# A change to a kernel

A Trainium2 kernel in raw Bass. Each change is traced through the code before it is run; then its result is given, and at the end why.

## The inputs

From the reference program:

~~~python
kernel_name = 'mk_sandwich_d1_jaxref_r4_e963f2'
_drawn_inputs = setup_inputs
def setup_inputs(seed: int=0):
    np.random.seed(seed)
    _w = jnp.asarray
    def _L0_attn_setup():
        import jax, jax.numpy as jnp
        import numpy as np
        NUM_HEADS = 32
        HIDDEN = 512
        HEAD_DIM = HIDDEN // NUM_HEADS
        BATCH = 2
        SEQ = 512
        STD = 0.02
        def _split_heads(x):
            b, s, _ = x.shape
            return x.reshape(b, s, NUM_HEADS, HEAD_DIM).transpose(0, 2, 1, 3)
        key = jax.random.key(seed)
        ks = jax.random.split(key, 9)
        def w(k):
            return jax.random.normal(k, (HIDDEN, HIDDEN), dtype=jnp.float32) * STD
        return {'hidden_states': jax.random.normal(ks[0], (BATCH, SEQ, HIDDEN), dtype=jnp.float32), 'Wq': w(ks[1]), 'bq': jnp.zeros((HIDDEN,), jnp.float32), 'Wk': w(ks[2]), 'bk': jnp.zeros((HIDDEN,), jnp.float32), 'Wv': w(ks[3]), 'bv': jnp.zeros((HIDDEN,), jnp.float32), 'Wo': w(ks[4]), 'bo': jnp.zeros((HIDDEN,), jnp.float32)}
    _L0_attn_in = _L0_attn_setup()
    def _L0_ffn_setup():
        import jax, jax.numpy as jnp
        import numpy as np
        B, S, H, I = (1, 64, 512, 1536)
        def _quantized_matmul(x, w, scale):
            wq = w.astype(jnp.float8_e4m3fn).astype(x.dtype)
            y = jnp.einsum('bsi,io->bso', x, wq)
            return y * scale
        key = jax.random.key(seed)
        ks = jax.random.split(key, 7)
        return {'x': jax.random.normal(ks[0], (B, S, H), dtype=jnp.float32), 'gate_w': jax.random.normal(ks[1], (H, I), dtype=jnp.float32) * 0.02, 'up_w': jax.random.normal(ks[2], (H, I), dtype=jnp.float32) * 0.02, 'down_w': jax.random.normal(ks[3], (I, H), dtype=jnp.float32) * 0.02, 'gate_scale': jax.random.uniform(ks[4], (I,), dtype=jnp.float32, minval=0.5, maxval=1.5), 'up_scale': jax.random.uniform(ks[5], (I,), dtype=jnp.float32, minval=0.5, maxval=1.5), 'down_scale': jax.random.uniform(ks[6], (H,), dtype=jnp.float32, minval=0.5, maxval=1.5)}
    _L0_ffn_in = _L0_ffn_setup()
    _d = {'L0_attn_hidden_states': _L0_attn_in['hidden_states'], 'L0_attn_Wq': _L0_attn_in['Wq'], 'L0_attn_bq': _L0_attn_in['bq'], 'L0_attn_Wk': _L0_attn_in['Wk'], 'L0_attn_bk': _L0_attn_in['bk'], 'L0_attn_Wv': _L0_attn_in['Wv'], 'L0_attn_bv': _L0_attn_in['bv'], 'L0_attn_Wo': _L0_attn_in['Wo'], 'L0_attn_bo': _L0_attn_in['bo'], 'L0_ffn_gate_w': _L0_ffn_in['gate_w'], 'L0_ffn_up_w': _L0_ffn_in['up_w'], 'L0_ffn_down_w': _L0_ffn_in['down_w'], 'L0_ffn_gate_scale': _L0_ffn_in['gate_scale'], 'L0_ffn_up_scale': _L0_ffn_in['up_scale'], 'L0_ffn_down_scale': _L0_ffn_in['down_scale']}
    _x0 = _d['L0_attn_hidden_states']
    _d['L0_attn_hidden_states'] = jax.random.normal(jax.random.fold_in(jax.random.key(seed), 1), (8, 512, 512), dtype=_x0.dtype)
    del _x0
    return _d
def setup_inputs(seed=0):
    import zlib
    import numpy as np
    out = dict(_drawn_inputs(seed))
    spreads = {'L0_attn_bq': (0.0, 0.8),
     'L0_attn_bk': (0.0, 0.8),
     'L0_attn_bv': (0.0, 0.1),
     'L0_attn_bo': (0.0, 0.1)}
    factors = {'L0_attn_Wq': 2.875, 'L0_attn_Wk': 2.825}
    for name, (base, spread) in spreads.items():
        noise = np.random.default_rng([zlib.crc32(name.encode()), seed]).standard_normal(out[name].shape)
        drawn = base * np.exp(spread * noise) if base else spread * noise
        out[name] = jnp.asarray(drawn.astype(out[name].dtype))
    for name, factor in factors.items():
        out[name] = (out[name] * factor).astype(out[name].dtype)
    return out
~~~

## The kernel

This version passes the check below. Parts that the changes do not touch are left out, as marked.

~~~python
from contextlib import ExitStack
import concourse.bass as bass
from concourse import mybir
F32 = mybir.dt.float32
F32R = mybir.dt.float32r
F16 = mybir.dt.float16
BF16 = mybir.dt.bfloat16
I32 = mybir.dt.int32
ALU = mybir.AluOpType
ACT = mybir.ActivationFunctionType
AX = mybir.AxisListType
P = 128
NH = 32
D = 16
GH = 4
EPS = 1e-5
SETS = 4
LEAD = 28
RING = 3
UNIT = 4096.0
IDENT, SUMS, STACKS_CLEAR, ONES, CONSTS = 2, 5, 7, 8, 8
# ... lines 22 to 29 left out
def sums(dve, n, T, width, stats, mean, spread, varpe, stat_done, step_done, half=0.5):
# ... lines 31 to 34 left out
def spreads(dve, n, T, width, stats, mean, spread, varpe, stat_done, step_done, half=0.5):
# ... lines 36 to 42 left out
def layer(nc, x, Wq, bq, Wk, bk, Wv, bv, Wo, bo, gate_w, up_w, down_w, gate_s, up_s, down_s, out):
    with ExitStack() as ctx:
        B, S, H = x.shape
        middle = nc.dram_tensor("middle_rows", [B + 1, S, H], F32, kind="Internal").ap()
        ident = ctx.enter_context(nc.sbuf_tensor("ident", [P, P], F32))
# ... lines 48 to 53 left out
def ffn_tiles(nc, ctx, B, S, H, I):
    T = S // P
    KC = H // P
    F = I // P
    sb = lambda name, shape, dt=F32: ctx.enter_context(nc.sbuf_tensor(name, shape, dt))
    ps = lambda name, shape: ctx.enter_context(nc.psum_tensor(name, shape, F32))
    sem = lambda name: ctx.enter_context(nc.semaphore(name))
# ... lines 61 to 75 left out
    f.xT_l = sb("xT_low_ffn", [P, 2, KC, S], F16)
# ... lines 77 to 84 left out
    f.w_in = {n: sem(f"{n}_weights_in") for n in ("gate", "up", "down")}
# ... lines 86 to 95 left out
def attention_pass(nc, ctx, block, ident, x, Wq, bq, Wk, bk, Wv, bv, Wo, bo, ffn_weights, ffn_scales, middle):
    B, S, H = x.shape
    T = S // P
    KC = H // P
    G = NH // GH
    O = G // 2
    STEPS = G * T
    turns = ExitStack()
    sb = lambda name, shape, dt=F32: turns.enter_context(nc.sbuf_tensor(name, shape, dt))
    keep = lambda name, shape, dt=F32: ctx.enter_context(nc.sbuf_tensor(name, shape, dt, side="right"))
    ps = lambda name, shape: turns.enter_context(nc.psum_tensor(name, shape, F32))
    sem = lambda name: ctx.enter_context(nc.semaphore(name))
# ... lines 108 to 113 stand in the diff
    x_rows = sb("x_rows", [P, T, H])
    x_res = keep("x_residual", [P, 2, H])
    y = keep("y", [P, T, H])
    xT_h = sb("xT_high", [P, KC, S], F32R)
# ... lines 118 to 124 stand in the diff
    zeros = sb("zeros", [32, 2, S], F16)
    ones = sb("ones", [P, P], F32R)
    v_one = sb("v_around_ones", [P, 2, T, NH // 2, 3, D])
    q_st = sb("q_stack", [P, SETS * 2, S], F16)
    k_st = sb("k_stack", [P, SETS * 2, S], F16)
    probs = sb("probs", [P, 2, GH, S])
    cT_h = keep("ctxT_high", [P, O, S], F32R)
    cT_l = keep("ctxT_low", [P, O, S], F32R)
    ctx_raw = keep("ctx_raw", [P, 2, S])
    ctx_odd = keep("ctx_odd_groups", [P, S])
    den = keep("denominators", [P, 2, S])
    rec = keep("reciprocals", [P, S])
    two = keep("two", [P, 1])
    maxima = sb("maxima", [P, 2, GH * T])
    max_part = sb("max_parts", [GH * T, 2, PARTS, P], F16)
    norms = {n: {k: keep(f"{k}_{n}", s) for k, s in (("stats", [P, T, 6]), ("mean", [P, T]), ("spread", [P, 3, T]),
                                                   ("varpe", [P, T]), ("rstd", [P, T]), ("offset", [P, T]))} for n in ("in", "out")}
    rot = [ps(f"maxima_scores{i}", [P, S]) for i in range(RING)]
    work = [ps(f"scores{i}", [P, S]) for i in range(RING)]
    cps = ps("contexts", [P, S])
    side = ps("side", [P, S])
    w_in = {n: sem(f"w{n}_in") for n in "qkvo"}
    b_in = sem("biases_in")
    w_split = sem("w_split")
    w_high = sem("w_high")
# ... lines 150 to 163 stand in the diff
    res_in = [sem(f"x_residual_in{i}") for i in range(2)]
    ln_stat = {n: sem(f"ln_{n}_stat") for n in ("in", "out")}
    ln_step = {n: sem(f"ln_{n}_step") for n in ("in", "out")}
# ... lines 167 to 170 left out
    side_free = sem("side_free")
# ... lines 172 to 175 left out
    qk_h = sem("qk_high_ready")
    qk_high = sem("qk_high_rounded")
    qk_l = sem("qk_low_ready")
    stack_in = [sem(f"stack_in{i}") for i in range(SETS)]
# ... lines 180 to 195 left out
    c_norm = sem("ctx_normalised")
    c_l = sem("ctx_low_ready")
    yn_ready = sem("y_normalised")
# ... lines 199 to 204 stand in the diff
        g, k = divmod(i, GH * T)
        return "s", g, k // (2 * T) * 2 + 1 - k % 2, k // 2 % T
    def rot_start(lo, hi):
        for i in range(lo, hi):
# ... lines 209 to 211 left out
    def rot_step(b, n):
        lo = LEAD + n * T
        out = [(maximum(i % MAXIMA), b + i // MAXIMA) for i in range(lo, lo + T) if b + i // MAXIMA < B]
        if lo % (GH * T) == 0:
            later, g = divmod(lo // (GH * T) - 1, G)
# ... lines 217 to 224 left out
    rot_at = {e: p for p, e in enumerate(rot_order)}
    def probs_free(s):
        return PROBS0 + s - RING + 1
    ahead = [("q", 0), ("k", 0), ("q", 1), ("k", 1), ("v", 0), ("v", 1), ("v", 2)]
# ... lines 229 to 236 left out
    NEXT = 17
    side_ends = {n: (what, i) for n, (what, i, _, last) in side_steps.items() if last == KC}
    in_turn = [i for n, i in sorted(side_ends.items()) if n < NEXT and n]
    before_turn = [i for n, i in sorted(side_ends.items()) if n >= NEXT] + [side_ends[0]]
    side_order = [(i, 0) for i in ahead + [side_ends[0]]] + [(i, 0) for i in in_turn if i[0] != "o"]
    side_order += [(i, n) for n in range(1, B) for i in before_turn + in_turn]
# ... lines 243 to 250 stand in the diff
        if b == 0 and n == 0:
            lo = 0
        return (what, i, lo, hi, later) if ((what, i), later) in side_at else (None, 0, 0, 0, 0)
    def side_end(b, n):
        item = side_ends.get(n)
# ... lines 256 to 266 stand in the diff
        for g in (2 * i - 2, 2 * i - 1):
            if g >= 0:
                engine.wait_ge(stack_in[g % SETS], filled(n, g))
            elif n > 0:
                engine.wait_ge(stack_in[g % SETS], filled(n - 1, g + G))
    def slots(g):
        s = g % SETS
        return slice(s * 2, s * 2 + 2)
# ... lines 275 to 277 left out
    I = gate_w.shape[1]
    gate_d = nc.dram_tensor("gate_rounded", [H, I], F16, kind="Internal").ap()
    up_d = nc.dram_tensor("up_rounded", [H, I], F16, kind="Internal").ap()
    down_d = nc.dram_tensor("down_rounded", [I, H], F16, kind="Internal").ap()
    w_raws, w_magic = (shift[:], factor[:, 1, :].bitcast(F32)), shift_bits[:].bitcast(F32)
    w_out = factor[:, 0, 0:H // 2].bitcast(F16)
    jobs = [(w[c * P:c * P + P, q * H:q * H + H], d[c * P:c * P + P, q * H:q * H + H])
# ... lines 285 to 301 left out
    DOWN_PARTS = 4
    shared = Shared()
    shared.ffn, shared.minus_half, shared.XS = ffn, minus_half, XS
    shared.side_free, shared.side_items = side_free, SIDES + T
# ... lines 306 to 308 left out
    def _(sp):
        def load_weight(n, W, slot):
            dst = probs[:, slot]
            if n == "o":
                v = W.rearrange("(o e j d) n -> j e d o n", o=O, e=2, j=GH)
                for j in range(GH):
                    for e in range(2):
                        lo = 32 * j + D * e
                        sp.dma_start(dst[lo:lo + D, :, :], v[j, e]).then_inc(w_in[n], 16)
            else:
                sp.dma_start(dst, W.rearrange("(c p) n -> p c n", p=P)).then_inc(w_in[n], 16)
# ... lines 320 to 355 stand in the diff
                sp.dma_start(q_st[3 + 4 * r:P:64, slots(g), :], max_part[:, g % 2, r, :]).then_inc(m_in[g % 2], 16)
        def send_rows(n, t):
            sp.wait_ge(r_ready, (n - 1) * T + t + 1)
# ... lines 359 to 363 left out
        def denominators_even(k):
# ... lines 365 to 368 left out
            for j in range(GH):
                lo = 2 * D * j
                sp.dma_start(den[lo:lo + D, slot, :], ctx_raw[lo + D:lo + 2 * D, slot, :]).then_inc(den_even, 16)
        def contexts_together(k):
            slot = k % O % 2
            sp.wait_ge(c1_out, k + 1)
            for j in range(GH):
                lo = 2 * D * j
                sp.dma_start(den[lo + D:lo + 2 * D, slot, :], ctx_odd[lo:lo + D, :]).then_inc(den_odd, 16)
            sp.wait_ge(den_even, (k + 1) * GH * 16)
# ... lines 379 to 389 stand in the diff
        load_raw(1)
        sp.wait_ge(rot_full, rot_at[("x", T - 1), 0] + 1)
        load_x(1)
        max_rows(0, 0)
        def turn(b, last):
            for n in range(STEPS):
                if n % T == 0:
                    later, g = divmod(n // T + SETS - 1, G)
                    if b + later < B:
                        if b * STEPS + n:
                            sp.wait_ge(st_full, GH * (b * STEPS + n))
# ... lines 401 to 421 stand in the diff
                if j is not None:
                    sp.wait_ge(quant, j + 1)
                    sp.dma_start(jobs[j][1], w_out).then_inc(quant_out, 16)
                    if j + 2 < len(jobs):
                        load_raw(j + 2)
                if n == 14 and last:
                    sp.wait_ge(side_free, side_at[("k", KC - 1), b] + 1)
                    sp.wait_ge(rot_free, rot_at[("x", T - 1), b] + 1)
# ... lines 430 to 435 stand in the diff
                    sp.dma_start(ffn.ds_rows[:], down_s.partition_broadcast(P)).then_inc(ffn.s_in, 16)
                if last and 15 <= n < 15 + 2 * KC:
                    name, c = ("gate", "up")[(n - 15) // KC], (n - 15) % KC
                    rows, dst = ((gate_d, ffn.gate_q), (up_d, ffn.up_q))[(n - 15) // KC]
                    sp.dma_start(dst[:, c, :], rows[c * P:c * P + P, :]).then_inc(ffn.w_in[name], 16)
                if last and 23 <= n < 23 + DOWN_PARTS:
                    part = ffn.F // DOWN_PARTS
                    blocks = slice((n - 23) * part, (n - 23) * part + part)
                    sp.dma_start(ffn.down_in[:, blocks, :], down_d.rearrange("(f p) h -> p f h", p=P)[:, blocks, :]).then_inc(ffn.w_in["down"], 16)
# ... lines 445 to 450 left out
        contexts_together(B * O - 1)
# ... lines 452 to 461 left out
    def _(pool):
        def inverse_std(name, n):
# ... lines 464 to 467 left out
            pool.tensor_tensor(a["offset"][:], a["mean"][:], a["rstd"][:], ALU.mult).then_inc(ln_offset[name], 1)
        pool.memset(ident[:], 0.0).then_inc(const_a, 1)
        pool.wait_ge(const_a, 1)
# ... lines 471 to 474 left out
        pool.memset(ones[:].bitcast(F32), 1.0).then_inc(const_a, 1)
        pool.memset(q_st[:], -UNIT).then_inc(const_a, 1)
        pool.memset(zeros[:], 0.0).then_inc(const_a, 1)
        pool.memset(v_one[:], 1.0).then_inc(const_a, 1)
        pool.wait_ge(const_a, 3)
        inverse_std("in", 0)
        def times_reciprocal(k, o):
            pool.wait_ge(den_rec, k + 1)
            pool.tensor_tensor(den[:, o % 2, :], den[:, o % 2, :], rec[:], ALU.mult).then_inc(den_one, 1)
        def normalise(k, o, last_use):
# ... lines 485 to 488 left out
            pool.tensor_tensor(den[:, o % 2, :], den[:, o % 2, :], rec[:], ALU.mult).then_inc(den_fine, 1)
            pool.wait_ge(den_fine, k + 1)
            pool.tensor_tensor(cT_h[:, o, :], ctx_raw[:, o % 2, :], den[:, o % 2, :], ALU.mult).then_inc(c_h, 1)
            pool.wait_ge(c_h, k + 1)
            pool.tensor_tensor(ctx_raw[:, o % 2, :], ctx_raw[:, o % 2, :], den[:, o % 2, :], ALU.mult).then_inc(c_norm, 1)
            pool.wait_ge(c_norm, k + 1)
            pool.tensor_tensor(cT_l[:, o, :], ctx_raw[:, o % 2, :], cT_h[:, o, :].bitcast(F32), ALU.subtract).then_inc(c_l, 1)
        def weight_sum(j):
            pool.wait_ge(magic, j + 1)
            w_raw = w_raws[j % 2]
            pool.tensor_tensor(w_raw, w_raw, w_magic, ALU.add).then_inc(summed, 1)
            pool.wait_ge(summed, j + 1)
            pool.tensor_tensor(w_raw, w_raw, w_magic, ALU.subtract).then_inc(rounded, 1)
        def weight_round(j):
            pool.wait_ge(big, j + 1)
            pool.tensor_tensor(w_magic, w_magic, w_magic, ALU.subtract).then_inc(not_number, 1)
            pool.wait_ge(not_number, j + 1)
            if j:
                pool.wait_ge(quant_out, j * 16)
            pool.tensor_tensor(w_out, w_raws[j % 2], w_magic, ALU.add).then_inc(quant, 1)
        def add_residual(n, t):
# ... lines 510 to 527 stand in the diff
            refilled(pool, n, item[1])
# ... lines 529 to 534 stand in the diff
                if before and before[0][0] in "qk":
                    parts(before[1], before[0])
                if n == 2 and b:
# ... lines 538 to 540 left out
                if n == 5 and not last:
# ... lines 542 to 544 left out
                if n == 16:
                    normalise(b * O, 0, side_at[("o", T - 1), b] + 1 if b else None)
# ... lines 547 to 549 left out
                    times_reciprocal(b * O + 1, 1)
                if n == 21:
                    normalise(b * O + 1, 1, None)
# ... lines 553 to 564 stand in the diff
                    weight_sum(j)
                j = job_at(ROUND_AT, b, n)
                if j is not None:
                    weight_round(j)
                if last and n == 27:
# ... lines 570 to 578 left out
    @block.scalar
    def _(act):
        act.sem_inc(p_full, PROBS0)
# ... lines 582 to 598 stand in the diff
        def side_high(n, item, at):
            what, i = item
            if what not in "qk":
                return
# ... lines 603 to 615 stand in the diff
            act.copy(xT_h[:, :, t * P:t * P + P], rot[p % RING][:].rearrange("p (c t) -> p c t", c=KC)).then_inc(xTh, 1)
        def normalise(name, rows, done, n, t):
            act.wait_ge(ln_offset[name], n + 1)
            act.activation(rows[:, t, :], rows[:, t, :], ACT.Identity, bias=norms[name]["offset"][:, t:t + 1],
                           scale=norms[name]["rstd"][:, t:t + 1]).then_inc(done, 1)
        def contexts_even(b, o):
# ... lines 622 to 624 left out
            act.copy(ctx_raw[:, o % 2, :], cps[:]).then_inc(c0_out, 1)
        def contexts_odd(k):
# ... lines 627 to 630 left out
            act.copy(ctx_odd[:], cps[:]).then_inc(c1_out, 1)
# ... lines 632 to 637 left out
        def invert_back(k):
            act.wait_ge(den_ln, k + 1)
            act.activation(rec[:], rec[:], ACT.Exp, scale=-1.0).then_inc(den_rec, 1)
# ... lines 641 to 657 stand in the diff
        side_high(0, ("q", 1), side_at[("q", 1), 0])
        side_high(0, ("k", 1), side_at[("k", 1), 0])
        weight_high("o")
        act.wait_ge(const_a, CONSTS)
        def turn(b, last):
            for n in range(STEPS):
                g, c = divmod(n, T)
                before = side_end(b, n - 1)
                if XT0 <= n < XT0 + T and not last:
# ... lines 667 to 674 stand in the diff
                    act.activation(probs[:, n % 2, j, :], work[(b * (GH * STEPS) + GH * n + j) % RING][:], ACT.Exp, scale=float(D) ** -0.5).then_inc(p_full, 1)
                    if j == 1 and inverted >= 0:
                        invert(inverted, inverted % O)
                    if j == 1 and refined >= 0:
                        refine(refined, refined % O)
                    if j == 3 and inverted >= 0:
                        invert_back(inverted)
# ... lines 682 to 685 left out
                if n in (6, 7, 8, 9) and not last:
# ... lines 687 to 706 left out
    def _(dve):
        dve.wait_ge(const_a, 2)
# ... lines 709 to 711 left out
        def weight_low(n):
            i = "qkvo".index(n)
            for c in range(KC):
                dve.wait_ge(w_high, i * KC + c + 1)
                src, high, dst = probs[:, i % 2, c, :], w_h[n][:, c, :].bitcast(F32), w_l[n][:, c, :]
                if n in "qk":
                    src = src.rearrange("p (a u e d) -> p a e d u", u=2, e=2, d=D)
                    high, dst = (a.rearrange("p (a e d u) -> p a e d u", u=2, e=2, d=D) for a in (high, dst))
                last = dve.tensor_tensor(dst, src, high, ALU.subtract)
            last.then_inc(w_split, 1)
        def stats(name, rows, t):
            dve.bn_stats(norms[name]["stats"][:, t, :], rows[:, t, :]).then_inc(ln_stat[name], 1)
        def moments(name, n, parts=(sums, spreads)):
            a = norms[name]
            for part in parts:
                part(dve, n, T, H, a["stats"], a["mean"], a["spread"], a["varpe"], ln_stat[name], ln_step[name], -0.5)
        def normalise(name, rows, done, n, t):
            if t == 0:
                dve.wait_ge(ln_rstd[name], n + 1)
            dve.tensor_scalar(rows[:, t, :], rows[:, t, :], norms[name]["mean"][:, t:t + 1],
                              norms[name]["rstd"][:, t:t + 1], ALU.add, ALU.mult).then_inc(done, 1)
        def take(n, item):
            what, i = item
            at = side_at[item, n]
            bank = START_BANKS[at % 3] if n == 0 and item in ahead else side
            if what == "v":
                dve.wait_ge(side_full, at + 1)
                for e in range(2):
                    dst = v_one[:, n % 2, i, :, 2 * e, :].rearrange("p (a j) d -> p a j d", j=GH)
                    src, bias = (a.rearrange("p (a e j d) -> p e a j d", e=2, j=GH, d=D)[:, e] for a in (bank[:], bv_rows[:]))
# ... lines 742 to 753 stand in the diff
                dve.wait_ge(rows_out, (n - 1) * T * 16)
            dve.tensor_tensor(y[:, t, :], (ffn.acc[:, t, :] if n == B else side[:]), bo_rows[:], ALU.add).then_inc(side_free, 1)
        def reduce_maxima(n, item):
            p = rot_at[item, n]
            bank = rot[p % RING]
            if item[0] == "s":
                _, g, j, qc = item
                at = j % 2 * 2 * T + j // 2 * T + qc
                dve.wait_ge(rot_full, p + 1)
                dve.tensor_reduce(maxima[:, g % 2, at:at + 1], bank[:], AX.X, ALU.max).then_inc(rot_free, 1)
            elif item[0] == "x":
                toks = slice(item[1] * P, item[1] * P + P)
                dve.wait_ge(xTh, n * T + item[1] + 1)
                dve.tensor_tensor(xT_l[:, :, toks], bank[:].rearrange("p (c t) -> p c t", c=KC),
                                  xT_h[:, :, toks].bitcast(F32), ALU.subtract).then_inc(rot_free, 1)
            elif item[0] == "f":
                toks = slice(item[1] * P, item[1] * P + P)
                dve.wait_ge(ffn.xTh, item[1] + 1)
                dve.scalar_tensor_tensor(ffn.xT_l[:, 0, :, toks], bank[:].rearrange("p (c t) -> p c t", c=KC), XS,
                                         ffn.xT_h[:, 0, :, toks], ALU.mult, ALU.subtract).then_inc(rot_free, 1)
            else:
                g = item[1]
                rows = bank[0:GH * T, 0:P]
                dve.wait_ge(rot_full, p + 1)
                dve.wait_ge(m_in[g % 2], MAX0 + (n * (G // 2) + g // 2) * MAXROWS)
                dve.tensor_scalar(max_part[:, g % 2, 0, :], rows, 1.0 / UNIT, None, ALU.mult).then_inc(max_step, 1)
                dve.wait_ge(max_step, n * G + g + 1)
# ... lines 781 to 799 stand in the diff
        moments("in", 0)
        for t in range(T):
            normalise("in", x_rows, xn_ready, 0, t)
# ... lines 803 to 820 stand in the diff
        take(0, ("v", 1))
        reductions(10, 16)
        take(0, ("v", 2))
        reductions(16, LEAD)
        dve.wait_ge(const_a, CONSTS)
        def first_rows():
# ... lines 827 to 830 left out
            aggregate(dve, 0, T, H, a["stats"], a["mean"], a["spread"], a["varpe"], ffn.ln_stat["in"], ffn.ln_step["in"])
            dve.wait_ge(ffn.s_in, 48)
            dve.tensor_scalar(ffn.gs[:], ffn.gs_in[:], 1.0 / XS, None, ALU.mult).then_inc(ffn.s_ready, 1)
            dve.tensor_scalar(ffn.us[:], ffn.us_in[:], 1.0 / XS, None, ALU.mult).then_inc(ffn.s_ready, 1)
        def turn(b, last):
            for n in range(STEPS):
# ... lines 837 to 840 left out
                if last and n == 27:
                    dve.wait_ge(ffn.ln_rstd["in"], 1)
                    for t in range(T):
                        dve.tensor_scalar(ffn.x_rows[:, t, :], ffn.x_rows[:, t, :], ffn.norms["in"]["mean"][:, t:t + 1],
                                          ffn.norms["in"]["rstd"][:, t:t + 1], ALU.subtract, ALU.mult).then_inc(ffn.xn_ready, 1)
                k = -1
                for item, of in items:
# ... lines 848 to 853 left out
                    if k == 1 and before and before[0][0] == "o":
                        dve.wait_ge(side_free, side_at[before] + 1)
# ... lines 856 to 865 left out
                if last and n >= STEPS - DOWN_PARTS:
                    part, i = ffn.F // DOWN_PARTS, n - STEPS + DOWN_PARTS
# ... lines 868 to 893 left out
    def _(pe):
        pe.sem_inc(pv_done, PV0)
        pe.wait_ge(const_a, IDENT)
        def product(out, left, right, first, last):
            for i, (a, c) in enumerate(((0, 0), (1, 0), (0, 1))):
                mm = pe.matmul(out, left[a], right[c], start=first and i == 0, stop=last and i == 2)
            return mm
        def side_piece(at, n, item, c):
            what, i = item
            starts = n == 0 and item in ahead
            bank = START_BANKS[at % 3] if starts else side
# ... lines 905 to 910 left out
            if what in "qk":
                mm = product(bank[:], (w_h[what][:, c, toks], w_l[what][:, c, toks]),
                             (xT_h[:, c, :], xT_l[:, c, :]), c == 0, c == KC - 1)
            elif what == "v":
                mm = product(bank[:], (xT_h[:, c, toks], xT_l[:, c, toks]),
                             (w_h["v"][:, c, :], w_l["v"][:, c, :]), c == 0, c == KC - 1)
            else:
                if c == 0:
                    pe.wait_ge(c_l, n * O)
                mm = product(ffn.acc[:, i, :] if n == B else side[:], (cT_h[:, c, toks], cT_l[:, c, toks]),
# ... lines 921 to 923 left out
        def rot_item(n, item):
            p = rot_at[item, n]
            bank = rot[p % RING]
            if p >= RING:
                pe.wait_ge(rot_free, p - RING + 1)
            if item[0] == "s":
                _, g, j, qc = item
                if j == 1 and qc == 0:
                    pe.wait_ge(stack_in[g % SETS], filled(n, g))
                s = (g % SETS) * 2 + j // 2
                half = slice(64 * (j % 2), 64 * (j % 2) + 64)
                mm = pe.matmul(bank[:], q_st[half, s, qc * P:qc * P + P], k_st[half, s, :], start=True, stop=True)
            elif item[0] in "xf":
                rows = x_rows if item[0] == "x" else ffn.x_rows
                if item[0] == "x":
                    pe.wait_ge(xn_ready, n * T + item[1] + 1)
                else:
                    pe.wait_ge(ffn.xn_ready, item[1] + 1)
                for c in range(KC):
                    mm = pe.transpose(bank[:, c * P:c * P + P], rows[:, item[1], c * P:c * P + P], ident[:])
            else:
                g = item[1]
                pe.wait_ge(rot_free, rot_at[maximum((g + 1) * GH * T - 1), n] + 1)
                mm = pe.transpose(bank[0:GH * T, 0:P], maxima[:, g % 2, :], ident[:])
            mm.then_inc(rot_full, 1)
        def score(b, n, j):
# ... lines 950 to 954 left out
            s = (g % SETS) * 2 + j // 2
            half = slice(64 * (j % 2), 64 * (j % 2) + 64)
            mm = pe.matmul(work[i % RING][:], k_st[half, s, c * P:c * P + P], q_st[half, s, :], start=True, stop=True)
            mm.then_inc(st_full, 1)
        def contexts(b, n):
            g, c = divmod(n, T)
            pe.wait_ge(p_full, PROBS0 + (b * STEPS + n + 1) * GH)
            if g == 0:
                pe.wait_ge(side_free, side_at[("v", c), b] + 1)
# ... lines 964 to 968 left out
            for j in range(GH):
                pair = slice(g % 2, g % 2 + 2)
# ... lines 971 to 981 stand in the diff
            for c in range(KC):
                side_piece(side_at[(what, i), 0], 0, (what, i), c)
        def maxima_products(lo, hi):
# ... lines 985 to 998 stand in the diff
        maxima_products(0, 5)
        whole("v", 0)
# ... lines 1001 to 1005 left out
        pe.wait_ge(side_free, side_at[("v", 1), 0] + 1)
        pe.wait_ge(o_low, KC)
        pe.wait_ge(const_a, CONSTS)
        def turn(b, last):
            for n in range(STEPS):
                items = rot_step(b, n)
                what, i, lo, hi, later = side_step(b, n)
                if items and items[0][0][0] == "x":
                    rot_item(items[0][1], items[0][0])
# ... lines 1015 to 1039 left out
def ffn_pass(nc, ctx, block, shared, ident, middle, out):
    B, S, H = out.shape
    T = S // P
    KC = H // P
    XS = shared.XS
    f = shared.ffn
    F = f.F
    gate_q, up_q, down_q, gs, us, ds_rows = f.gate_q, f.up_q, f.down_q, f.gs, f.us, f.ds_rows
    x_rows, x_res, y, xT_h, xT_l, gate, fuse, fuse_h, fuse_l = f.x_rows, f.x_res, f.y, f.xT_h, f.xT_l, f.gate, f.fuse, f.fuse_h, f.fuse_l
    norms, ring, acc = f.norms, f.ring, f.acc
    f_down_ready = f.down_ready
    w_in, s_ready, x_in, ln_stat, ln_step, ln_rstd, xn_ready, xTh = f.w_in, f.s_ready, f.x_in, f.ln_stat, f.ln_step, f.ln_rstd, f.xn_ready, f.xTh
    TURN = F - 2
    sem = lambda name: ctx.enter_context(nc.semaphore(name))
# ... lines 1054 to 1202 left out
    def _(pe):
        def transposes(n, half):
# ... lines 1205 to 1207 left out
            for c in (2 * half, 2 * half + 1):
                for t in range(T):
                    mm = pe.transpose(ring[:, half, c % 2, t * P:t * P + P], x_rows[:, t, c * P:c * P + P], ident[:])
                mm.then_inc(xT_full, 1)
        def gate_up(b, f, first):
# ... lines 1213 to 1223 left out
            for w, weight in enumerate((gate_q, up_q)):
                for c in range(KC):
                    for i, part in enumerate((xT_h, xT_l)):
                        mm = pe.matmul(ring[:, f % 2, w, :], weight[:, c, f * P:f * P + P], part[:, b % 2, c, :],
                                       start=(c == 0 and i == 0), stop=(c == KC - 1 and i == 1))
                mm.then_inc(gu_full, 1)
        def down(b, f, first):
# ... lines 1231 to 1236 left out
            for t in range(T):
                toks = slice(t * P, t * P + P)
                for i, part in enumerate((fuse_h, fuse_l)):
                    mm = pe.matmul(acc[:, t, :], part[:, f % 2, toks], down_q[:, f, :],
# ... lines 1241 to 1276 left out
~~~

## The check

Each version is built for the chip and then run in the instruction-level simulator with its race detector on. The run must end, and the outputs must be finite and agree with the reference within bounds. A version can fail by a data race, a semaphore race, a deadlock, NaN or inf, wrong values, a read of memory that it has not written, or a refusal by the build. The simulator fills memory that was never written with NaN and refuses most reads of bytes that still belong to an earlier tile.

## Change 1, to the kernel above

~~~diff
--- before.py
+++ after.py
@@ -108,6 +108,11 @@
     w_h = {n: (keep if n == "o" else sb)(f"w{n}_high", [P, KC, H], F32R) for n in "qkvo"}
     w_l = {n: (keep if n == "o" else sb)(f"w{n}_low", [P, KC, H], F32R) for n in "qkvo"}
     b_qk = keep("bias_qk", [P, 2, O])
+    b_raw = keep("bias_qk_unscaled", [P, 2, O])
+    sizes = keep("channel_squares", [P, 2, O])
+    s_shift = keep("channel_shift_small", [P, O])
+    s_steps = keep("channel_shift_steps", [P, O], I32)
+    s_qk = keep("channel_factors_qk", [P, 2, O], I32)
     bv_rows = sb("bias_v_rows", [P, H])
     bo_rows = keep("bias_o_rows", [P, H])
     minus_half = keep("minus_half", [P, T])
@@ -118,7 +123,6 @@
     xT_l = sb("xT_low", [P, KC, S], F32R)
     qkT = sb("qkT", [P, 4, S], F16)
     qk_sum = sb("qk_sum", [P, S])
-    b_row, b_turned = y[0:1, 0:2, :], y[0:1, 2:4, :]
     shift = sb("channel_shift", [P, H])
     shift_bits = sb("channel_shift_bits", [P, H], I32)
     factor = sb("channel_factors", [P, 2, H], I32)
@@ -150,14 +154,9 @@
     b_rows_in = sem("bias_qk_rows_in")
     squared = sem("squares_ready")
     sizes_full = sem("channel_squares_summed")
-    b_squared = sem("bias_squares_ready")
-    q_size_out = sem("channel_squares_q_copied")
     k_clear = sem("k_stack_cleared")
     o_low = sem("wo_low_ready")
     factor_step = sem("channel_factor_step")
-    b_scaled = sem("bias_rows_scaled")
-    q_scaled = sem("wq_scaled")
-    k_scaled = sem("wk_scaled")
     units_in = sem("stack_units_in")
     const_a = sem("constants_made")
     x_in = sem("x_in")
@@ -199,6 +198,7 @@
     r_ready = sem("row_sum_ready")
     rows_out = sem("rows_out")
     PROBS0, PV0, MAX0 = 3, 2, 16
+    FACTORS = 7
     MAXIMA = NH * T
     XT0 = 13
     def maximum(i):
@@ -243,8 +243,6 @@
     side_at = {e: p for p, e in enumerate(side_order)}
     SIDES = len(side_order)
     START_BANKS = (side, cps, work[2])
-    b_square = xT_l[0:1, 0:2, :]
-    q_size = ctx_raw[:, 0, :]
     def side_step(b, n):
         what, i, lo, hi = side_steps.get(n, (None, 0, 0, 0))
         later = b + of_next(n)
@@ -256,11 +254,8 @@
         return (item, b + of_next(n)) if item and (item, b + of_next(n)) in side_at else None
     def of_next(n):
         return 1 if n >= NEXT else 0
-    FIRST_QK = 4
-    def in_turn(n, item):
-        return n > 0 or item not in ahead
     def qk_number(n, item):
-        return (n * O + item[1]) * 2 + "qk".index(item[0]) - FIRST_QK
+        return (n * O + item[1]) * 2 + "qk".index(item[0])
     def filled(n, g):
         return (n * (G // SETS) + g // SETS + 1) * FILL
     def refilled(engine, n, i):
@@ -320,36 +315,40 @@
         def load_x(n):
             sp.dma_start(x_rows[:], x[n % B].rearrange("(t p) h -> p t h", p=P)).then_inc(x_in, 16)
         load_x(0)
-        for i, bias in enumerate((bq, bk)):
-            sp.dma_start(b_row[:, i, :], bias.rearrange("(a n) -> a n", a=1)).then_inc(b_rows_in, 16)
         load_weight("q", Wq, 0)
         load_weight("k", Wk, 1)
+        for i, bias in enumerate((bq, bk)):
+            turned = bias.rearrange("(o g u w) -> g u w o", g=2, u=2, w=2 * D)
+            for g in range(2):
+                for u in range(2):
+                    lo = 64 * g
+                    sp.dma_start(b_raw[lo + u:lo + 64:2, i, :], turned[g, u], allow_slow_non_contiguous=True).then_inc(b_rows_in, 16)
         sp.dma_start(bv_rows[:], bv.partition_broadcast(P)).then_inc(b_in, 16)
         sp.dma_start(bo_rows[:], bo.partition_broadcast(P)).then_inc(b_in, 16)
         sp.wait_ge(const_a, STACKS_CLEAR)
         sp.wait_ge(k_clear, 1)
         for r in range(PARTS):
             sp.dma_start(k_st[3 + 4 * r:P:64, :, :], q_st[2 * r:2 * r + 2, :, :]).then_inc(units_in, 16)
-        sp.wait_ge(b_scaled, 2 * O)
-        for i in range(2):
-            sp.dma_start(b_qk[:, i, :], b_turned[:, i, :], allow_slow_non_contiguous=True).then_inc(b_in, 16)
         sp.wait_ge(w_split, 1)
+        sp.wait_ge(squared, KC)
         load_weight("v", Wv, 0)
         sp.wait_ge(units_in, PARTS * 16)
-        def parts_made(n, item):
-            if in_turn(n, item):
-                sp.wait_ge(qk_l, qk_number(n, item) + 1)
-            else:
-                sp.wait_ge(side_free, side_at[item, n] + 1)
-        def fill(n, g):
+        def fill_zeros(g):
+            sp.dma_start(q_st[3:P:4, slots(g), :], zeros[:]).then_inc(stack_in[g % SETS], 16)
+        def fill_q(n, g):
             half = slice(64 * (g % 2), 64 * (g % 2) + 64)
-            sp.dma_start(q_st[3:P:4, slots(g), :], zeros[:]).then_inc(stack_in[g % SETS], 16)
-            parts_made(n, ("q", g // 2))
+            sp.wait_ge(qk_l, qk_number(n, ("q", g // 2)) + 1)
             for r, (part, _) in enumerate(PRODUCTS):
                 sp.dma_start(q_st[r:P:4, slots(g), :], qkT[half, part, :]).then_inc(stack_in[g % SETS], 16)
-            parts_made(n, ("k", g // 2))
+        def fill_k(n, g):
+            half = slice(64 * (g % 2), 64 * (g % 2) + 64)
+            sp.wait_ge(qk_l, qk_number(n, ("k", g // 2)) + 1)
             for r, (_, part) in enumerate(PRODUCTS):
                 sp.dma_start(k_st[r:P:4, slots(g), :], qkT[half, 2 + part, :]).then_inc(stack_in[g % SETS], 16)
+        def fill(n, g):
+            fill_zeros(g)
+            fill_q(n, g)
+            fill_k(n, g)
         def max_rows(n, g):
             sp.wait_ge(rot_free, rot_at[("t", g), n] + 1)
             for r in range(PARTS):
@@ -379,11 +378,17 @@
             for j in range(GH):
                 lo = 2 * D * j
                 sp.dma_start(ctx_raw[lo + D:lo + 2 * D, slot, :], ctx_odd[lo + D:lo + 2 * D, :]).then_inc(ctx_in, 16)
-        fill(0, 0)
-        fill(0, 1)
+        for g in range(3):
+            fill_zeros(g)
+        for g in range(2):
+            fill_q(0, g)
+        for g in range(2):
+            fill_k(0, g)
         sp.wait_ge(w_split, 2)
+        sp.wait_ge(squared, 2 * KC)
         load_weight("o", Wo, 1)
-        fill(0, 2)
+        fill_q(0, 2)
+        fill_k(0, 2)
         def load_raw(j):
             sp.dma_start(w_raws[j % 2], jobs[j][0]).then_inc(raw_in[j % 2], 16)
         load_raw(0)
@@ -401,21 +406,23 @@
                         fill(b + later, g)
                 if n % 8 == 5:
                     denominators_even(b * O + n // 8)
-                if n % 8 == 1 and b * O + n // 8:
+                if n % 8 == 1 and b * O + n // 8 and not (last and n > 1):
                     contexts_together(b * O + n // 8 - 1)
                 if n % T == 1:
                     later, g = divmod(n // T + 1, G)
                     if b + later < B:
                         max_rows(b + later, g)
+                if n % 8 == 1 and last and n > 1:
+                    contexts_together(b * O + n // 8 - 1)
                 if n == 6 and b:
                     load_residual(b, 0)
                     load_residual(b, 1)
-                if n == 23 and b:
+                if n == (26 if last else 23) and b:
                     load_residual(b, 2)
                     load_residual(b, 3)
                     send_rows(b, 0)
                     send_rows(b, 1)
-                if n == 27 and b:
+                if n == (30 if last else 27) and b:
                     send_rows(b, 2)
                     send_rows(b, 3)
                 j = job_at(STORE_AT, b, n)
@@ -430,6 +437,7 @@
                     sp.wait_ge(rows_out, T * 16)
                     sp.dma_start(ffn.x_rows[:], middle[1].rearrange("(t p) h -> p t h", p=P)).then_inc(ffn.x_in, 16)
                     sp.wait_ge(quant_out, len(jobs) * 16)
+                if n == 18 and last:
                     gate_s, up_s, down_s = ffn_scales
                     sp.dma_start(ffn.gs_in[:], gate_s.rearrange("(f p) -> p f", p=P), allow_slow_non_contiguous=True).then_inc(ffn.s_in, 16)
                     sp.dma_start(ffn.us_in[:], up_s.rearrange("(f p) -> p f", p=P), allow_slow_non_contiguous=True).then_inc(ffn.s_in, 16)
@@ -510,18 +518,6 @@
             pool.wait_ge(yn_ready, (n - 1) * T + t + 1)
             pool.wait_ge(res_in[t % 2], ((n - 1) * 2 + t // 2 + 1) * 16)
             pool.tensor_tensor(y[:, t, :], y[:, t, :], x_res[:, t % 2, :], ALU.add).then_inc(r_ready, 1)
-        pool.wait_ge(factor_step, 4)
-        pool.wait_ge(b_rows_in, 32)
-        for i in range(2):
-            for o in range(O):
-                row, by = (a.rearrange("p (g u e d) -> p g e d u", g=2, u=2, e=2)
-                           for a in (b_row[0:1, i, o * P:o * P + P], factor[0:1, i, o * P:o * P + P].bitcast(F32)))
-                dst = b_turned[:, i, :].rearrange("p (g e d u o) -> p o g e d u", g=2, e=2, u=2, o=O)[:, o]
-                pool.tensor_tensor(dst, row, by, ALU.mult).then_inc(b_scaled, 1)
-        for c in range(KC):
-            pool.wait_ge(w_high, 3 * KC + c + 1)
-            pool.tensor_tensor(w_l["o"][:, c, :], probs[:, 1, c, :], w_h["o"][:, c, :].bitcast(F32), ALU.subtract).then_inc(o_low, 1)
-        pool.wait_ge(const_a, CONSTS)
         def parts(n, item):
             number, part = qk_number(n, item), 2 * "qk".index(item[0])
             pool.wait_ge(side_free, side_at[item, n] + 1)
@@ -529,6 +525,12 @@
             pool.tensor_copy(qkT[:, part, :], qk_sum[:]).then_inc(qk_high, 1)
             pool.wait_ge(qk_high, number + 1)
             pool.tensor_tensor(qkT[:, part + 1, :], qk_sum[:], qkT[:, part, :], ALU.subtract).then_inc(qk_l, 1)
+        for item in ahead[:4]:
+            parts(0, item)
+        for c in range(KC):
+            pool.wait_ge(w_high, 3 * KC + c + 1)
+            pool.tensor_tensor(w_l["o"][:, c, :], probs[:, 1, c, :], w_h["o"][:, c, :].bitcast(F32), ALU.subtract).then_inc(o_low, 1)
+        pool.wait_ge(const_a, CONSTS)
         def turn(b, last):
             for n in range(STEPS):
                 before = side_end(b, n - 1)
@@ -553,12 +555,12 @@
                 if n == 22 and b:
                     add_residual(b, 0)
                     add_residual(b, 1)
-                if n == 25 and b:
+                if n == (27 if last else 25) and b:
                     add_residual(b, 2)
                     add_residual(b, 3)
-                if n == 26:
+                if n == (28 if last else 26):
                     times_reciprocal(b * O + 2, 2)
-                if n == (28 if last else 27):
+                if n == (29 if last else 27):
                     normalise(b * O + 2, 2, None)
                 j = job_at(SUM_AT, b, n)
                 if j is not None:
@@ -582,17 +584,16 @@
         act.preload_act_table_set("natural_log_exp_and_others")
         def squares(n):
             i = "qk".index(n)
-            act.wait_ge(w_in[n], 16)
             for c in range(KC):
-                act.activation((cT_h, cT_l)[i][:, c, :], probs[:, i, c, :], ACT.Square).then_inc(squared, 1)
+                src = probs[:, i, c, :].rearrange("p (a u e d) -> p a e d u", u=2, e=2, d=D)
+                dst = (cT_h, cT_l)[i][:, c, :].rearrange("p (a e d u) -> p a e d u", u=2, e=2, d=D)
+                act.activation(dst, src, ACT.Square).then_inc(squared, 1)
         def weight_high(n):
             i = "qkvo".index(n)
-            if n in "vo":
-                act.wait_ge(w_in[n], 128 if n == "o" else 16)
+            act.wait_ge(w_in[n], 128 if n == "o" else 16)
             for c in range(KC):
                 src, dst = probs[:, i % 2, c, :], w_h[n][:, c, :]
                 if n in "qk":
-                    act.wait_ge((q_scaled, k_scaled)[i], c + 1)
                     src = src.rearrange("p (a u e d) -> p a e d u", u=2, e=2, d=D)
                     dst = dst.rearrange("p (a e d u) -> p a e d u", u=2, e=2, d=D)
                 act.copy(dst, src).then_inc(w_high, 1)
@@ -603,13 +604,10 @@
             bank = START_BANKS[at % 3] if n == 0 and item in ahead else side
             act.wait_ge(side_full, at + 1)
             part = 2 * "qk".index(what)
-            if in_turn(n, item):
-                if qk_number(n, item) > 0:
-                    act.wait_ge(qk_l, qk_number(n, item))
-                act.activation(qk_sum[:], bank[:], ACT.Identity, bias=b_qk[:, part // 2, i:i + 1]).then_inc(side_free, 1)
-                return
-            refilled(act, n, i)
-            act.activation(qkT[:, part, :], bank[:], ACT.Identity, bias=b_qk[:, part // 2, i:i + 1]).then_inc(qk_h, 1)
+            if qk_number(n, item) > 0:
+                act.wait_ge(qk_l, qk_number(n, item))
+            act.activation(qk_sum[:], bank[:], ACT.Identity, bias=b_qk[:, part // 2, i:i + 1],
+                           scale=s_qk[:, part // 2, i:i + 1].bitcast(F32)).then_inc(side_free, 1)
         def turned_high(n, t):
             p = rot_at[("x", t), n]
             act.wait_ge(rot_full, p + 1)
@@ -641,17 +639,13 @@
         def refine(k, o):
             act.wait_ge(den_one, k + 1)
             act.activation(den[:, o % 2, :], den[:, o % 2, :], ACT.Identity, bias=two[:], scale=-1.0).then_inc(den_two, 1)
-        act.wait_ge(b_rows_in, 32)
-        act.activation(b_square, b_row[:], ACT.Square, scale=(H + 3.0) ** -0.5).then_inc(b_squared, 1)
-        squares("q")
-        act.wait_ge(sizes_full, 1)
-        act.copy(q_size, work[0][:]).then_inc(q_size_out, 1)
-        squares("k")
+        weight_high("q")
+        weight_high("k")
         for t in range(T):
             turned_high(0, t)
-        weight_high("q")
-        weight_high("k")
-        act.wait_ge(b_in, 64)
+        squares("q")
+        squares("k")
+        act.wait_ge(factor_step, FACTORS)
         side_high(0, ("q", 0), side_at[("q", 0), 0])
         side_high(0, ("k", 0), side_at[("k", 0), 0])
         weight_high("v")
@@ -667,8 +661,8 @@
                     turned_high(b + 1, n - XT0)
                 if before:
                     side_high(before[1], before[0], side_at[before])
-                inverted = {2: b * O - 1, 10: b * O, 20: b * O + 1, 26: b * O + 2}.get(n, -1)
-                refined = {3: b * O - 1, 11: b * O, 21: b * O + 1, 28 if last else 27: b * O + 2}.get(n, -1)
+                inverted = {2: b * O - 1, 10: b * O, 20: b * O + 1, 28 if last else 26: b * O + 2}.get(n, -1)
+                refined = {3: b * O - 1, 11: b * O, 21: b * O + 1, 29 if last else 27: b * O + 2}.get(n, -1)
                 act.wait_ge(pv_done, PV0 + b * STEPS + n - 1)
                 for j in range(GH):
                     act.wait_ge(st_full, b * (GH * STEPS) + GH * n + j + 1)
@@ -742,12 +736,6 @@
                     dve.tensor_tensor(dst, src, bias, ALU.add).then_inc((v_half, side_free)[e], 1)
             elif what == "o":
                 take_out(at, n, i)
-            else:
-                k = (n * O + i) * 2 + "qk".index(what)
-                part = 2 * "qk".index(what)
-                dve.wait_ge(qk_h, k + 1)
-                dve.scalar_tensor_tensor(qkT[:, part + 1, :], bank[:], b_qk[:, part // 2, i:i + 1], qkT[:, part, :],
-                                         ALU.add, ALU.subtract).then_inc(side_free, 1)
         def take_out(at, n, t):
             dve.wait_ge(side_full, at + 1)
             if n > 1:
@@ -781,19 +769,21 @@
                 dve.scalar_tensor_tensor(max_part[:, g % 2, 1, :], rows, 1.0 / UNIT, max_part[:, g % 2, 0, :],
                                          ALU.mult, ALU.subtract).then_inc(rot_free, 1)
         def channel_factors():
-            dve.wait_ge(q_size_out, 1)
-            dve.wait_ge(sizes_full, 2)
-            dve.tensor_tensor(shift[:], work[1][:].bitcast(I32), q_size.bitcast(I32), ALU.subtract).then_inc(factor_step, 1)
+            dve.wait_ge(b_rows_in, 8 * 16)
+            dve.scalar_tensor_tensor(sizes[:], b_raw[:], 1.0 / (H + 3.0), b_raw[:], ALU.mult, ALU.mult).then_inc(factor_step, 1)
+            dve.wait_ge(sizes_full, 1)
             dve.wait_ge(factor_step, 1)
-            dve.tensor_scalar(shift_bits[:], shift[:], 2.0 ** -25, None, ALU.mult).then_inc(factor_step, 1)
+            sums_in = work[0][:, 0:4 * O].rearrange("p (i o w) -> p i o w", i=2, w=2)[:, :, :, 0]
+            dve.tensor_tensor(sizes[:], sums_in, sizes[:], ALU.add).then_inc(factor_step, 1)
             dve.wait_ge(factor_step, 2)
+            dve.tensor_tensor(s_shift[:], sizes[:, 1, :].bitcast(I32), sizes[:, 0, :].bitcast(I32), ALU.subtract).then_inc(factor_step, 1)
+            dve.wait_ge(factor_step, 3)
+            dve.tensor_scalar(s_steps[:], s_shift[:], 2.0 ** -25, None, ALU.mult).then_inc(factor_step, 1)
+            dve.wait_ge(factor_step, 4)
             for i, sign in enumerate((1.0, -1.0)):
-                dve.tensor_scalar(factor[:, i, :], shift_bits[:], sign * 2.0 ** 23, 127.0 * 2.0 ** 23, ALU.mult, ALU.add).then_inc(factor_step, 1)
-            dve.wait_ge(factor_step, 3)
-            dve.wait_ge(factor_step, 4)
-            for i, done in enumerate((q_scaled, k_scaled)):
-                for c in range(KC):
-                    dve.tensor_tensor(probs[:, i, c, :], probs[:, i, c, :], factor[:, i, :].bitcast(F32), ALU.mult).then_inc(done, 1)
+                dve.tensor_scalar(s_qk[:, i, :], s_steps[:], sign * 2.0 ** 23, 127.0 * 2.0 ** 23, ALU.mult, ALU.add).then_inc(factor_step, 1)
+            dve.wait_ge(factor_step, 6)
+            dve.tensor_tensor(b_qk[:], b_raw[:], s_qk[:].bitcast(F32), ALU.mult).then_inc(factor_step, 1)
         dve.wait_ge(x_in, 16)
         for t in range(T):
             stats("in", x_rows, t)
@@ -803,18 +793,14 @@
         def reductions(lo, hi):
             for part, n in rot_start(lo, hi):
                 reduce_maxima(n, part)
-        channel_factors()
+        weight_low("q")
         for t in range(T):
             reduce_maxima(0, ("x", t))
-        weight_low("q")
         weight_low("k")
-        take(0, ("q", 0))
-        take(0, ("k", 0))
+        channel_factors()
         weight_low("v")
         reductions(0, 5)
-        take(0, ("q", 1))
-        take(0, ("k", 1))
-        dve.wait_ge(b_in, 64)
+        dve.wait_ge(b_in, 32)
         dve.wait_ge(const_a, ONES)
         take(0, ("v", 0))
         reductions(5, 10)
@@ -971,11 +957,15 @@
                 mm = pe.matmul(cps[32 * j:32 * j + 32, :], v_one[:, b % 2, c, g // 2 * GH + j, pair, :].rearrange("p e d -> p (e d)"),
                                probs[:, n % 2, j, :], start=(c == 0), stop=(c == T - 1))
             mm.then_inc(pv_done, 1)
-        def channel_sums(i):
-            for c in range(KC):
-                pe.wait_ge(squared, i * KC + c + 1)
-                pe.matmul(work[i][:], ones[:], (cT_h, cT_l)[i][:, c, :], start=(c == 0), stop=False)
-            pe.matmul(work[i][:], ones[0:1, :], b_square[:, i, :], start=False, stop=True).then_inc(sizes_full, 1)
+        def channel_sums():
+            for i in range(2):
+                pe.wait_ge(squared, (i + 1) * KC)
+                for o in range(O):
+                    at = 2 * (i * O + o)
+                    for c in range(KC):
+                        mm = pe.matmul(work[0][:, at:at + 2], (cT_h, cT_l)[i][:, c, o * P:o * P + P], ones[:, 0:2],
+                                       start=(c == 0), stop=(c == KC - 1))
+            mm.then_inc(sizes_full, 1)
         def whole(what, i):
             if i == 0:
                 pe.wait_ge(w_split, "qkv".index(what) + 1)
@@ -985,14 +975,10 @@
             for part, n in rot_start(lo, hi):
                 rot_item(n, part)
         pe.wait_ge(const_a, SUMS)
-        pe.wait_ge(b_squared, 1)
-        channel_sums(0)
-        rot_item(0, ("x", 0))
-        rot_item(0, ("x", 1))
-        channel_sums(1)
-        rot_item(0, ("x", 2))
-        rot_item(0, ("x", 3))
+        for t in range(T):
+            rot_item(0, ("x", t))
         whole("q", 0)
+        channel_sums()
         whole("k", 0)
         whole("q", 1)
         whole("k", 1)
~~~

### Trace

1. Hunks in order.
 - New buffers `b_raw`, `sizes`, `s_shift`, `s_steps`, `s_qk`. `b_row`/`b_turned` leave `y`.
 - Six semaphores go (`b_squared`, `q_size_out`, `b_scaled`, `q_scaled`, `k_scaled` and users). `FACTORS = 7` is new.
 - `b_square`, `q_size`, `FIRST_QK`, `in_turn` go; `qk_number` starts at 0.
 - SP: eight bias DMAs on `b_rows_in`, two fewer on `b_in`, `squared` waits before the v and o loads, fill split into zeros/q/k, some last-turn steps moved.
 - Pool: bias turning removed; `parts` for the four ahead q/k items comes before the low half of Wo.
 - ACT: permuted squares, high parts before squares, `side_high` always writes `qk_sum` with scale `s_qk` and increments `side_free`.
 - DVE: `take` loses its q/k branch; `channel_factors` works on [P, 2, O].
 - PE: `channel_sums` writes 16 columns of `work[0]`, after `whole("q", 0)`.

2. Bias layout. With O = 4, `(o g u w)` is 4·2·2·32 = 512. `turned[g, u]` is [32, 4]; the destination `b_raw[lo + u:lo + 64:2, i, :]` is 32 partitions by 4. Column o·128 + g·64 + u·32 + w goes to partition 64g + 2w + u. The weight permutation `(a u e d) -> (a e d u)` sends it to 64a + 2(16e + d) + u, with a = 2o + g. They agree. Eight DMAs give 128, and DVE waits for `8 * 16` before reading.

3. `b_in`. Only `bv_rows` and `bo_rows` remain, 2·16 = 32, matching `dve.wait_ge(b_in, 32)`. ACT's removed wait guarded `b_qk`, now made by DVE as increment 7 of `factor_step`. ACT waits `FACTORS` = 7: one for the bias squares, one sum, one shift, one step, two factors, one product. The count matches.

4. `channel_sums`. Does the accumulation survive in one bank? For each (i, o) four matmuls run start to stop into `work[0][:, at:at + 2]`, with at = 0, 2, …, 14. Each start clears bank bits, but the earlier groups are finished and, as the Trainium skill's PSUM page states, the data stay. `sums_in` views 16 columns as [2, 4, 2] and takes w = 0: [P, 2, 4], all written. DVE reads one PSUM operand, which is legal. `ones` sits behind `const_a >= SUMS`.

5. Squares and slots. `squares("q")` reads `probs[:, 0]`; the v load waits `w_split` 1 and `squared` KC = 4. `squares("k")` reads slot 1; the o load waits `w_split` 2 and `squared` 8. Both readers of each slot are covered.

6. Does start-up deadlock? PE's fourth transpose waits `rot_free` 1. DVE does `weight_low("q")` (needs `w_high` from ACT, which needs only `w_in`), then x reductions on `xTh`. ACT does both highs, four `turned_high`, then squares. PE `whole("q", 0)` needs `w_split` 1, then `squared`; DVE's factors need `sizes_full`; ACT's `side_high` needs factors. No cycle appears.

7. Pool `parts` for q1 calls `refilled(pool, 0, 1)`: g = 0 and 1 must be filled. SP issues zeros 0–2, q for 0 and 1 on `qk_l` 1, k for 0 and 1 on `qk_l` 2. Those need Pool's first two items only, so this wait can be met.

8. Who increments `side_free` now? In order of `side_at`: q0 = 0 (bank `side`), k0 = 1 (`cps`), q1 = 2 (`work[2]`), k1 = 3 (`side`), v0 = 4 (`cps`), v1 = 5 (`work[2]`), v2 = 6 (`side`). Before, DVE's `take` made all seven increments on one queue. After, ACT makes the first four (`.then_inc(side_free, 1)` on the `qk_sum` write) and DVE makes v0 to v2. Is v0's increment ordered after k1's?

9. Trace of ACT k1: `side_high` has `act.wait_ge(qk_l, qk_number(n, item))` = 3. `qk_l` 3 is Pool's second part of q1, which waits the full fills of g = 0 and g = 1, and then two Pool ops run. So ACT's fourth increment is late. ACT's q1 increment needs `qk_l` 2.

10. Trace of DVE v0: `weight_low("v")`, `reductions(0, 5)`, `b_in` 32, `const_a`, then `side_full` 5. The first five maxima have g = 0, so PE needs `stack_in[0]` at `filled(0, 0)`, that is q0 and k0 only. Then comes `whole("v", 0)`, with `w_split` 3 from `weight_low("v")`, which needs `weight_high("v")`, which ACT issues before `side_high` q1. Its bank `cps` was freed by k0. The bank waits of `side_piece` are in lines left out; three start banks need `side_free` 2 for v0, since k0 is the second.

11. Nothing printed puts v0 behind ACT's q1 or k1. PE has issued q1 and k1 by then, but issuing them needs only banks `work[2]` and, for k1, q0's release. ACT reading them is a separate event. DVE's increment for v0 can therefore be the third or fourth to arrive.

12. Which waits suffer? `parts` for k1 has `pool.wait_ge(side_free, side_at[item, n] + 1)` = 4. It can be met by q0, k0, q1, v0 while ACT has not written k1 into `qk_sum`. Pool would then copy q1's sums as k1's, unordered with ACT's write. The wait for v2's bank `side`, whose last user is k1, would be at 4 as well. Timing is no comfort: k1 needs both groups' fills plus two Pool operations, while v0 needs group 0's fill, five small products and reductions.

13. Is the same mix safe inside turns? Inside the turns every side item uses the single bank `side`, so each product presumably follows the previous release and the increments of ACT and DVE come in turn. The three-bank start has no such serialisation.

14. Remaining places. `weight_sum` buffers `shift`, `shift_bits` and `factor` lose their earlier writer; the `magic` writer is in lines left out. SP's last-turn reorderings move `load_residual`, `send_rows`, `contexts_together`, with Pool and ACT shifts matching (28 and 29); no broken pair is visible. Reuse of `work[0]` by the first score comes after PE's wait for v1's release, which DVE issues after its factor chain.

15. Weighing. Layout, counts, accumulation and slot reuse close. The open fault is `side_free`: two engines increment it unordered during start-up, and Pool's wait for 4 can be met by the wrong one. A data race on `qk_sum` would be its consequence. The forecast is a semaphore race, with doubt only from the unseen bank waits.

Verdict before the run: it fails with a semaphore race (chance of passing: 27 in 100).

### Result

The version failed with a semaphore race.

~~~text
SemaphoreRace: DVE (I-6241) increments semaphore 128:side_free from 4 to 5 and is not ordered after Pool (I-1691)'s wait for it >= 3, which can be met by Activation (I-2937) (incremented it to 3) and also by this update: on hardware the wait may pass after either.
~~~

## Trying a fix

Steps 8 to 12 found this fault. In the message, DVE's 4 to 5 is v0's increment of `side_free`; Pool's wait for 3 is `parts` of q1, and Activation's increment to 3 is q1's. Pool's wait for 4, for k1, is equally exposed, and one DVE wait for all four increments covers both.

~~~diff
--- before.py
+++ after.py
@@ -803,4 +803,5 @@
         dve.wait_ge(b_in, 32)
         dve.wait_ge(const_a, ONES)
+        dve.wait_ge(side_free, side_at[("k", 1), 0] + 1)
         take(0, ("v", 0))
         reductions(5, 10)
~~~

`side_at` of k1 is 3, so DVE waits for four increments, all from Activation, before v0 adds its own; the increments counted by Pool's waits for 3 and 4 then precede it. Activation's k1 needs Pool's q1 parts and the fills of groups 0 and 1, none of which needs v0 taken, so no cycle shows. The doubt is in the moved last-turn steps and in left-out waits, which the first error may have hidden. Chance of passing: 77 in 100.

The patched version passed the check.

The pass confirms that the wait closes the reported race and that the start-up ends without deadlock; the patched version was not run on a chip. It is a cure, and every line of the change stays. It gives up an overlap: v0's bias add, and DVE's reductions from 5 on behind it, now wait for Activation's k1. The pass also answers the forecast's doubt about the moved last-turn steps and left-out waits, though no run tested those hunks alone.

## Why change 1 failed

For a wait for at least a count, an increment that the wait did not count is safe when it is ordered after the wait, or after the increments that the wait counted. The message supplies the converse: ordered after neither, it may be what lets the wait pass.

Before the change, `take` on DVE made the seven start-up increments on one queue, so their order was the queue's order. After it, ACT makes the first four and DVE the last three, and v0's increment is ordered neither after Pool's wait for 3 nor after ACT's increment for q1.

A chip could be harmed: if v0's increment came before q1's, Pool could copy `qk_sum` before ACT had written q1 there. No run shows that harm.

The trace in hindsight. The forecast was right. Step 8 decided it, asking who increments `side_free`, and steps 10 and 11 found no order for v0. Step 1 is false: "Six semaphores go", where the diff removes five, the ones it names. Steps 12 and 15 put the fault at Pool's wait for 4 (k1). That hazard is real by the code, but the message names the wait for 3 (q1), which step 11's "third or fourth" covers. The patched version closes both. Bank waits in steps 10 and 12 rested on left-out lines, and step 13 on "presumably". The first result settles the doubt kept for unseen bank waits: none ordered this pair.

To carry over. When a change moves some increments of a counting semaphore to another engine, check for each wait on it whether the other engine's later increments can arrive early and make up the count.
